# Score operands rebuilt: q packed as high and low halves, k high duplicated, separate k low buffer, with semaphores, fill schedule and score matmuls reworked

A Trainium2 kernel in raw Bass, reviewed for correctness before it was run.

## The reference

~~~python
import numpy as np
import jax
import jax.numpy as jnp
def _softmax(x, axis=-1):
    return jax.nn.softmax(x, axis=axis)
def _gelu(x):
    return jax.nn.gelu(x, approximate=True)
def _silu(x):
    return jax.nn.silu(x)
def _sigmoid(x):
    return jax.nn.sigmoid(x)
def _layernorm(x, axis=-1, eps=1e-05):
    m = jnp.mean(x, axis=axis, keepdims=True)
    v = jnp.var(x, axis=axis, keepdims=True)
    return (x - m) / jnp.sqrt(v + eps)
def _scatter_add(tgt, idx, src, axis=0):
    return tgt.at[idx].add(src)
def _segment_sum(src, seg, n):
    return jax.ops.segment_sum(src, seg, n)
kernel_name = 'mk_seq_postln_d1_jaxref_r4_f3922a'
def setup_inputs(seed: int=0):
    np.random.seed(seed)
    _w = jnp.asarray
    def _L0_attn_setup():
        import jax, jax.numpy as jnp
        import numpy as np
        B, SEQ, EMBED, HEADS = (1, 1024, 1024, 16)
        HEAD_DIM = EMBED // HEADS
        ROT = 64
        MASKED_BIAS = -1000000000.0
        def _rotate_every_two(x):
            x1 = x[..., ::2]
            x2 = x[..., 1::2]
            return jnp.stack((-x2, x1), axis=-1).reshape(x.shape)
        def _apply_rope(x, sin, cos):
            sin = jnp.repeat(sin, 2, axis=-1)[None, :, None, :]
            cos = jnp.repeat(cos, 2, axis=-1)[None, :, None, :]
            return x * cos + _rotate_every_two(x) * sin
        key = jax.random.key(seed)
        ks = jax.random.split(key, 5)
        s = 0.02
        return {'hidden_states': jax.random.normal(ks[0], (B, SEQ, EMBED), jnp.float32), 'w_q': jax.random.normal(ks[1], (EMBED, EMBED), jnp.float32) * s, 'w_k': jax.random.normal(ks[2], (EMBED, EMBED), jnp.float32) * s, 'w_v': jax.random.normal(ks[3], (EMBED, EMBED), jnp.float32) * s, 'w_out': jax.random.normal(ks[4], (EMBED, EMBED), jnp.float32) * s}
    _L0_attn_in = _L0_attn_setup()
    def _L0_ffn_setup():
        import jax, jax.numpy as jnp
        import numpy as np
        key = jax.random.key(seed)
        k1, k2, k3 = jax.random.split(key, 3)
        B, S, D_in, D_out = (4, 512, 1024, 1024)
        x = jax.random.normal(k1, (B, S, D_in), dtype=jnp.float32)
        weight = jax.random.randint(k2, (D_out, D_in), -32, 32, dtype=jnp.int32).astype(jnp.int8)
        scales = (jax.random.uniform(k3, (D_out,), dtype=jnp.float32) * 0.002 + 0.0005).astype(jnp.float16)
        return {'x': x, 'weight': weight, 'scales': scales}
    _L0_ffn_in = _L0_ffn_setup()
    _d = {'L0_attn_hidden_states': _L0_attn_in['hidden_states'], 'L0_attn_w_q': _L0_attn_in['w_q'], 'L0_attn_w_k': _L0_attn_in['w_k'], 'L0_attn_w_v': _L0_attn_in['w_v'], 'L0_attn_w_out': _L0_attn_in['w_out'], 'L0_ffn_weight': _L0_ffn_in['weight'], 'L0_ffn_scales': _L0_ffn_in['scales']}
    _x0 = _d['L0_attn_hidden_states']
    _d['L0_attn_hidden_states'] = jax.random.normal(jax.random.fold_in(jax.random.key(seed), 1), (4, 512, 1024), dtype=_x0.dtype)
    del _x0
    return _d
def reference(L0_attn_hidden_states, L0_attn_w_q, L0_attn_w_k, L0_attn_w_v, L0_attn_w_out, L0_ffn_weight, L0_ffn_scales):
    def _L0_attn_ref(hidden_states, w_q, w_k, w_v, w_out):
        import jax, jax.numpy as jnp
        import numpy as np
        B, SEQ, EMBED, HEADS = (1, 1024, 1024, 16)
        HEAD_DIM = EMBED // HEADS
        ROT = 64
        MASKED_BIAS = -1000000000.0
        def _rotate_every_two(x):
            x1 = x[..., ::2]
            x2 = x[..., 1::2]
            return jnp.stack((-x2, x1), axis=-1).reshape(x.shape)
        def _apply_rope(x, sin, cos):
            sin = jnp.repeat(sin, 2, axis=-1)[None, :, None, :]
            cos = jnp.repeat(cos, 2, axis=-1)[None, :, None, :]
            return x * cos + _rotate_every_two(x) * sin
        Bt, S, E = hidden_states.shape
        q = (hidden_states @ w_q.T).reshape(Bt, S, HEADS, HEAD_DIM)
        k = (hidden_states @ w_k.T).reshape(Bt, S, HEADS, HEAD_DIM)
        v = (hidden_states @ w_v.T).reshape(Bt, S, HEADS, HEAD_DIM)
        inv_freq = 1.0 / 10000.0 ** (jnp.arange(0, ROT, 2, dtype=jnp.float32) / ROT)
        sinusoid = jnp.arange(S, dtype=jnp.float32)[:, None] * inv_freq[None, :]
        sin, cos = (jnp.sin(sinusoid), jnp.cos(sinusoid))
        q = jnp.concatenate([_apply_rope(q[..., :ROT], sin, cos), q[..., ROT:]], axis=-1)
        k = jnp.concatenate([_apply_rope(k[..., :ROT], sin, cos), k[..., ROT:]], axis=-1)
        q = q.transpose(0, 2, 1, 3).astype(jnp.float32)
        k = k.transpose(0, 2, 1, 3).astype(jnp.float32)
        v = v.transpose(0, 2, 1, 3)
        scores = jnp.einsum('bhqd,bhkd->bhqk', q, k)
        causal = jnp.tril(jnp.ones((S, S), dtype=bool))[None, None]
        scores = jnp.where(causal, scores, MASKED_BIAS)
        scores = scores / jnp.sqrt(jnp.float32(HEAD_DIM))
        attn = jax.nn.softmax(scores, axis=-1).astype(v.dtype)
        out = jnp.einsum('bhqk,bhkd->bhqd', attn, v)
        out = out.transpose(0, 2, 1, 3).reshape(Bt, S, E)
        return out @ w_out.T
    def _L0_ffn_ref(x, weight, scales):
        import jax, jax.numpy as jnp
        import numpy as np
        w_dequant = weight.astype(jnp.float32) * scales.astype(jnp.float32)[:, None]
        return jnp.einsum('bsi,oi->bso', x, w_dequant)
    x = L0_attn_hidden_states
    x = _layernorm(x + _L0_attn_ref(x, L0_attn_w_q, L0_attn_w_k, L0_attn_w_v, L0_attn_w_out), axis=-1)
    x = _layernorm(x + _L0_ffn_ref(x, L0_ffn_weight, L0_ffn_scales), axis=-1)
    return x
_drawn_inputs = setup_inputs
def setup_inputs(seed=0):
    import zlib
    import numpy as np
    out = dict(_drawn_inputs(seed))
    spreads = {}
    factors = {}
    for name, (base, spread) in spreads.items():
        noise = np.random.default_rng([zlib.crc32(name.encode()), seed]).standard_normal(out[name].shape)
        drawn = base * np.exp(spread * noise) if base else spread * noise
        out[name] = jnp.asarray(drawn.astype(out[name].dtype))
    for name, factor in factors.items():
        out[name] = (out[name] * factor).astype(out[name].dtype)
    return out
~~~

## The kernel before

This version passed the check below.

Parts that the change does not touch are left out, as marked.

~~~python
from contextlib import ExitStack
import concourse.bass as bass
from concourse import mybir
F32 = mybir.dt.float32
F32R = mybir.dt.float32r
F16 = mybir.dt.float16
I8 = mybir.dt.int8
I32 = mybir.dt.int32
ACT = mybir.ActivationFunctionType
ALU = mybir.AluOpType
P = 128
BATCHES, SEQ, EMBED = 4, 512, 1024
HEADS, HEAD_DIM = 16, 64
GROUPS = 4
GROUP_HEADS = HEADS // GROUPS
TOK_TILES = SEQ // P
E_TILES = EMBED // P
TASKS = TOK_TILES * GROUP_HEADS
UNIT = 1024
G_UNITS, WO_UNITS, W8_UNITS, X_UNITS = 6, 8, 8, 4
HALF = EMBED // 2
SCALE = float(HEAD_DIM) ** -0.5
MASKED = -1.0e30
EPS = 1e-05
QKU, VU = 4, 2
ROUNDS = 2 * (4 + 2)
PAIRS = TASKS // 2
UNITS = TASKS // 4
STEPS = TASKS + 4
def layer_program(nc, x_units, x_rows, w_units, w8_units, scales, cos_table, sin_table, out):
    ctx = ExitStack()
    with ctx:
        def sb(name, shape, dt=F32):
            return ctx.enter_context(nc.sbuf_tensor(name, shape, dt))
        def pb(name):
            return ctx.enter_context(nc.psum_tensor(name, [P, 512], F32))
        def sem(name):
            return ctx.enter_context(nc.semaphore(name))
        w_raw = [sb(f"w_raw{i}", [P, UNIT]) for i in range(2)]
        w_hi = [sb(f"w_hi{i}", [P, UNIT], F32R) for i in range(4)]
        w_lo = [sb(f"w_lo{i}", [P, UNIT], F32R) for i in range(4)]
        x_hi = sb("x_hi", [P, E_TILES, SEQ], F32R)
        x_lo = sb("x_lo", [P, E_TILES, SEQ], F32R)
        ot_hi = sb("ot_hi", [P, TOK_TILES, E_TILES, P], F32R)
        ot_lo = sb("ot_lo", [P, TOK_TILES, E_TILES, P], F32R)
        y = [sb(f"y{t}", [P, EMBED]) for t in range(TOK_TILES)]
        k_st = sb("k_st", [P, GROUP_HEADS, SEQ], F32R)
        q_st = sb("q_st", [P, GROUP_HEADS, 2, SEQ], F32R)
        qk_raw = [sb(f"qk_raw{u}", [P, SEQ]) for u in range(QKU)]
        w8_words = [raw[:, :].bitcast(I32) for raw in qk_raw]
        w8 = [words.bitcast(I8).rearrange("p (u c) -> p u c", u=2) for words in w8_words]
        qk_swap = [sb(f"qk_swap{i}", [P, SEQ]) for i in range(2)]
        cos_sb = sb("cos_sb", [P, SEQ])
        sin_sb = sb("sin_sb", [P, SEQ])
        v_sb = sb("v_sb", [P, TOK_TILES, GROUP_HEADS, 2 * HEAD_DIM], F32R)
        prob = [sb(f"prob{i}", [P, SEQ]) for i in range(3)]
        pt_hi = [sb(f"pt_hi{i}", [P, TOK_TILES, 2 * P], F32R) for i in range(2)]
        pt_lo = [sb(f"pt_lo{i}", [P, TOK_TILES, 2 * P], F32R) for i in range(2)]
        o_part = sb("o_part", [P, 2 * P])
        o_sum = sb("o_sum", [P, 2 * P])
        mask = sb("mask", [P, SEQ])
        ident = sb("ident", [P, P])
        scale_sb = sb("scale_sb", [P, EMBED])
# ... lines 64 to 74 left out
        u_ps = [pb("u_ps0"), pb("u_ps1")]
        s_ps = [pb("s_ps0"), pb("s_ps1")]
        t_ps = [pb("t_ps0"), pb("t_ps1")]
        o_ps = [pb("o_ps0"), pb("o_ps1")]
        op_ps = [s_ps + u_ps, t_ps + o_ps]
        w_loaded = [sem(f"w_loaded{i}") for i in range(2)]
        x_loaded = [sem(f"x_loaded{x}") for x in range(X_UNITS)]
        y_loaded = [sem(f"y_loaded{t}") for t in range(TOK_TILES)]
        stored = [sem(f"stored{t}") for t in range(TOK_TILES)]
        swapped = [sem(f"swapped{i}") for i in range(2)]
        tables_loaded = sem("tables_loaded")
        w8_loaded = sem("w8_loaded")
        consts_ready = sem("consts_ready")
        consts_step = sem("consts_step")
        scale_ready = sem("scale_ready")
        w_hi_ready, w_ready = sem("w_hi_ready"), sem("w_ready")
        x_hi_ready, x_ready, x_used = sem("x_hi_ready"), sem("x_ready"), sem("x_used")
        qk_done, v_done = sem("qk_done"), sem("v_done")
        qk_evacuated = sem("qk_evacuated")
        sin_mul, cos_mul, roped = sem("sin_mul"), sem("cos_mul"), sem("roped")
        qk_hi_ready, q_ready, k_ready = sem("qk_hi_ready"), sem("q_ready"), sem("k_ready")
        q_lo_ready = sem("q_lo_ready")
        v_hi_ready, v_ready = sem("v_hi_ready"), sem("v_ready")
        s_done, max_done, exp_done = sem("s_done"), sem("max_done"), sem("exp_done")
        t_done, pt_hi_ready, pt_ready = sem("t_done"), sem("pt_hi_ready"), sem("pt_ready")
        rec_done, norm_done = sem("rec_done"), sem("norm_done")
        pv_done, o_part_ready, o_sum_done = sem("pv_done"), sem("o_part_ready"), sem("o_sum_done")
        ot_hi_ready, ot_ready = sem("ot_hi_ready"), sem("ot_ready")
        wo_slot_free, op_done, op_added = sem("wo_slot_free"), sem("op_done"), sem("op_added")
        stats_done, mv_done, ve_done = sem("stats_done"), sem("mv_done"), sem("ve_done")
        rstd_ready, x1_done = sem("rstd_ready"), sem("x1_done")
        x1tt_done, x1t_hi_ready, x1t_ready = sem("x1tt_done"), sem("x1t_hi_ready"), sem("x1t_ready")
        w8_ready, w8_free, ffn_done = sem("w8_ready"), sem("w8_free"), sem("ffn_done")
        z_mul, z_added, z_done = sem("z_mul"), sem("z_added"), sem("z_done")
        block = ctx.enter_context(nc.Block())
        def f32(ap):
            return ap.bitcast(F32)
        def task(tau):
            i = TOK_TILES - 1 - 2 * (tau // PAIRS) - tau % 2
            return i, tau // 2 % GROUP_HEADS, P * (i + 1)
        def unit_tiles(w):
            return slice(2, 4) if w < UNITS // 2 else slice(0, 2)
        def v_parts(tiles, part):
            blocks = v_sb[:, tiles, :, :].rearrange("p t (a j) (c d) -> p (t a) (j c) d", j=2, c=2)
            return blocks[:, :, 0:4:3, :] if part == "hi" else blocks[:, :, 1:3, :]
        def head_rows(j):
            return slice(j * HEAD_DIM, (j + 1) * HEAD_DIM), slice(j * 2 * P, (j + 1) * 2 * P)
        def g_pos(m, tails):
            return m * G_UNITS + tails * WO_UNITS
        def wo_pos(groups, b):
            return groups * G_UNITS + b * WO_UNITS
        G_SLOT = [0, 1, 0, 1, 2, 3]
        SPLIT_STEP = {2: 4, 3: 7, 4: 8, 5: 11}
        AHEAD_STEP = {0: 13, 1: 16}
        ROUND_STEP = {13: [(0, 0)], 14: [(0, 1)], 15: [(1, 0), (1, 1)], 16: [(2, 0)], 17: [(2, 1)], 18: [(3, 0), (3, 1)]}
        DOUBLE_STEP = {17: 0, 19: 2}
        W8_ORDER = [0, 4, 1, 5, 2, 3, 6, 7]
        def program(body, tail, prologue, eng):
            prologue()
            with eng.Fori(0, BATCHES - 1) as b:
                with eng.Fori(0, GROUPS - 2) as g:
                    body(b, g, ahead="group")
                body(b, GROUPS - 2, ahead="group", last_x=True)
                body(b, GROUPS - 1, ahead="wo", new_x=True)
                tail(b, b * GROUPS + (GROUPS + 1))
            last = BATCHES - 1
            with eng.Fori(0, GROUPS - 2) as g:
                body(last, g, ahead="group")
            body(last, GROUPS - 2, ahead="wo")
            body(last, GROUPS - 1, ahead=None, fill=False)
            tail(last, BATCHES * GROUPS)
        @block.sync
        def _(sp):
            def load_w(row, pos, unit, wait=True):
                i = unit % 2
                if wait:
# ... lines 151 to 155 left out
            def swap_qk(m, u):
                sp.wait_ge(qk_evacuated, m * QKU + (u + 1))
                for q in range(4):
                    sp.dma_start(qk_swap[u % 2][32 * q:32 * q + 32, :],
                                  qk_raw[u][32 * (q ^ 1):32 * (q ^ 1) + 32, :]).then_inc(swapped[u % 2], 16)
            def loads(g, m, tails, ahead):
                def unit(k):
# ... lines 163 to 179 left out
            def prologue():
# ... lines 181 to 190 left out
                sp.wait_ge(x_ready, X_UNITS)
            def body(b, g, ahead, fill=True, new_x=False, last_x=False):
                n = b * GROUPS + g
                m, tails = n + 1, b
# ... lines 195 to 202 left out
            def tail(b, groups):
                for w in range(2, WO_UNITS):
                    if w == 4:
                        sp.wait_ge(q_ready, groups * GROUP_HEADS)
                        sp.wait_ge(consts_ready, 1)
                        sp.wait_ge(k_ready, groups * GROUP_HEADS)
                        sp.wait_ge(consts_ready, 1)
                        for i in range(QKU):
# ... lines 211 to 223 left out
        def _(pool):
            def split_lo(pos, loads, unit, slot):
                pool.wait_ge(w_hi_ready, pos + 1)
                nc.gpsimd.tensor_tensor(w_lo[slot][:, :], w_raw[unit % 2][:, :], f32(w_hi[slot][:, :]),
                                        ALU.subtract).then_inc(w_ready, 1)
            def rotate(m, u):
                pool.wait_ge(swapped[u % 2], (m * 2 + u // 2 + 1) * 64)
# ... lines 231 to 240 left out
            def x_low(b, x):
                pool.wait_ge(x_hi_ready, b * X_UNITS + (x + 1))
                nc.gpsimd.tensor_tensor(x_lo[:, 2 * x:2 * x + 2, :],
                                        y[x][:, :].rearrange("p (e s) -> p e s", e=2),
                                        f32(x_hi[:, 2 * x:2 * x + 2, :]), ALU.subtract).then_inc(x_ready, 1)
            def group(b, m, tails, ahead_m, ahead, last_x):
                for s in range(STEPS + 2):
# ... lines 248 to 257 left out
            def prologue():
# ... lines 259 to 271 left out
                group(0, 0, 0, 1, "group", False)
            def body(b, g, ahead, fill=True, new_x=False, last_x=False):
                n = b * GROUPS + g
                group(b, n + 1 if fill else None, b, n + 2, ahead, last_x)
# ... lines 276 to 296 left out
        def _(act):
            def copy(dst, src):
                return nc.scalar.activation(dst, src, ACT.Copy)
            def split_hi(loads, unit, slot):
                act.wait_ge(w_loaded[unit % 2], (loads + 1) * 16)
                copy(w_hi[slot][:, :], w_raw[unit % 2][:, :]).then_inc(w_hi_ready, 1)
            def g_loads(m, tails, k):
                return m * (G_UNITS // 2) + tails * (WO_UNITS // 2) + k // 2
            def split_g(m, tails, k):
                if not (isinstance(m, int) and m == 0 and k in (0, 1, 4, 5)):
                    if k < 4:
                        act.wait_ge(qk_done, m * QKU + (k - 1))
                    else:
                        act.wait_ge(v_done, m * VU)
                split_hi(g_loads(m, tails, k), k, G_SLOT[k])
            def split_x(b, x):
                if not isinstance(b, int) or b > 0:
                    if x < X_UNITS - 1:
                        act.wait_ge(x_used, (b * GROUPS - 1) * 3 + (x + 1))
                    else:
                        act.wait_ge(v_done, b * GROUPS * VU)
                act.wait_ge(x_loaded[x], b * 16 + 16)
                copy(x_hi[:, 2 * x:2 * x + 2, :], y[x][:, :].rearrange("p (e s) -> p e s", e=2))\
                    .then_inc(x_hi_ready, 1)
            def evacuate_qk(m, u):
                act.wait_ge(qk_done, m * QKU + (u + 1))
                if u >= 2:
                    act.wait_ge(roped, m * QKU + (u - 1))
                elif not (isinstance(m, int) and m == 0):
                    act.wait_ge(q_ready, m * GROUP_HEADS)
                    act.wait_ge(k_ready, m * GROUP_HEADS)
                copy(qk_raw[u][:, :], u_ps[u % 2][:, :]).then_inc(qk_evacuated, 1)
            def qk_round(m, u, j):
                act.wait_ge(roped, m * QKU + (u + 1))
                if not (isinstance(m, int) and m == 0):
                    act.wait_ge(s_done, m * TASKS - (4 if u < 2 else 0))
                rows, head = head_rows(j)[0], u // 2 * 2 + j
                if u % 2 == 0:
                    for to in (rows, head_rows(1 - j)[0]):
                        copy(q_st[to, head, 0, :], qk_raw[u][rows, :]).then_inc(qk_hi_ready, 1)
                else:
                    copy(k_st[rows, head, :], qk_raw[u][rows, :]).then_inc(qk_hi_ready, 1)
            def q_low_double(m, u):
                for j in range(2):
                    act.wait_ge(q_lo_ready, m * GROUP_HEADS + (u + j + 1))
                    copy(q_st[head_rows(1 - j)[0], u + j, 1, :], f32(q_st[head_rows(j)[0], u + j, 1, :]))\
                        .then_inc(q_ready, 1)
            def v_round(m, v):
                act.wait_ge(v_done, m * VU + (v + 1))
                if not (isinstance(m, int) and m == 0):
                    act.wait_ge(pv_done, m * PAIRS + ((4 if v == 0 else 8) - PAIRS))
                tiles = slice(2, 4) if v == 0 else slice(0, 2)
                copy(v_parts(tiles, "hi"), u_ps[v][:, :].rearrange("p (a j d) -> p a j d", j=2, d=HEAD_DIM))\
                    .then_inc(v_hi_ready, 1)
            def exponentiate(n, tau):
                i, j, w = task(tau)
                act.wait_ge(max_done, n * TASKS * 2 + 2 * (tau + 1))
                nc.scalar.activation(prob[tau % 3][:, 0:w], prob[tau % 3][:, 0:w], ACT.Exp,
                                     bias=neg_max[:, tau % 2:tau % 2 + 1], scale=-1.0,
                                     accum_out=row_sum[:, tau % 2:tau % 2 + 1]).then_inc(exp_done, 1)
            def pt_round(n, tau):
                i, p = task(tau)[0], tau // 2
                act.wait_ge(t_done, n * TASKS + (tau + 1))
                if p >= 2 and tau % 2 == 0:
                    act.wait_ge(pv_done, n * PAIRS + (p - 1))
                copy(pt_hi[p % 2][:, 0:i + 1, i % 2 * P:i % 2 * P + P],
                     t_ps[tau % 2][:, 0:(i + 1) * P].rearrange("p (k q) -> p k q", q=P)).then_inc(pt_hi_ready, 1)
            def o_move(n, w):
                act.wait_ge(pv_done, n * PAIRS + (2 * w + 2))
                for j in range(2):
                    rows, cols = head_rows(j)
                    copy(o_part[rows, :], o_ps[w % 2][head_rows(1 - j)[0], cols]).then_inc(o_part_ready, 1)
            def ot_round(g, n, w):
                act.wait_ge(o_sum_done, n * UNITS * 2 + (2 * w + 2))
                act.wait_ge(consts_ready, 1)
                copy(ot_hi[:, unit_tiles(w), bass.ds(g * 2 + w % 2, 1), :].rearrange("p t e q -> p t (e q)"),
                     o_sum[:, :].rearrange("p (t q) -> p t q", q=P)).then_inc(ot_hi_ready, 1)
            def group(n, b, g, m, tails, ahead_m, ahead, last_x):
                for s in range(STEPS + 2):
                    if m is not None and s % 3 == 0 and 1 <= s // 3 <= QKU:
                        evacuate_qk(m, s // 3 - 1)
                    if n is not None and 2 <= s < TASKS + 2:
                        pt_round(n, s - 2)
                    if n is not None and s < TASKS:
                        exponentiate(n, s)
                    if n is not None and s >= 8 and s % 4 == 0:
                        o_move(n, (s - 8) // 4)
                    if n is not None and s >= 9 and s % 4 == 1:
                        ot_round(g, n, (s - 9) // 4)
                    for k, at in SPLIT_STEP.items():
                        if at == s and m is not None:
                            split_g(m, tails, k)
                    for k, at in AHEAD_STEP.items():
                        if at == s and ahead == "group":
                            split_g(ahead_m, tails, k)
                        if at == s and ahead == "wo":
                            act.wait_ge(qk_done, ahead_m * QKU + (k - 1))
                            split_hi(g_loads(ahead_m, tails, k), k, k)
                    if m is not None and s == 16:
                        v_round(m, 0)
                    if m is not None:
                        for u, j in ROUND_STEP.get(s, []):
                            qk_round(m, u, j)
                    if m is not None and s in DOUBLE_STEP:
                        q_low_double(m, DOUBLE_STEP[s])
                    if last_x and s >= 17 and s - 17 < X_UNITS:
                        split_x(b + 1, s - 17)
                    if m is not None and s == STEPS:
                        v_round(m, 1)
            def prologue():
                split_g(0, 0, 0)
                split_x(0, 0)
                split_x(0, 1)
                split_g(0, 0, 1)
                split_x(0, 2)
                split_x(0, 3)
                group(None, 0, 0, 0, 0, 1, "group", False)
                act.wait_ge(tables_loaded, 48)
                copy(scale_sb[:, :], scale_raw).then_inc(scale_ready, 1)
            def body(b, g, ahead, fill=True, new_x=False, last_x=False):
                n = b * GROUPS + g
                group(n, b, g, n + 1 if fill else None, b, n + 2, ahead, last_x)
            def tail(b, groups):
                for w in range(2, WO_UNITS):
                    if w < 4:
                        act.wait_ge(v_done, groups * VU)
                    elif w < 7:
                        act.wait_ge(wo_slot_free, b * 5 + (w - 3))
                    else:
                        act.wait_ge(op_done, b * 8 + 4)
                    split_hi(groups * (G_UNITS // 2) + b * (WO_UNITS // 2) + w // 2, w, w % 4)
                def int8_weights(f):
                    if f % 4 < 2:
                        act.wait_ge(wo_slot_free, b * 5 + (f % 4 + 4))
                    else:
                        act.wait_ge(op_done, b * 8 + 8)
                    act.wait_ge(w8_loaded, b * 64 + 64)
                    slot = w_hi[f] if f < 4 else w_lo[f - 4]
                    copy(slot[:, :], w8[f // 2][:, f % 2, :]).then_inc(w8_ready, 1)
                def x1t_round(t):
                    for k in range(2):
                        act.wait_ge(x1tt_done, b * 8 + (2 * t + k + 1))
                        copy(ot_hi[:, t, 4 * k:4 * k + 4, :], u_ps[k][:, :].rearrange("p (e q) -> p e q", e=4))\
                            .then_inc(x1t_hi_ready, 1)
                for f in W8_ORDER[:4]:
# ... lines 442 to 444 left out
                    int8_weights(f)
                for t in range(1, TOK_TILES):
                    x1t_round(t)
                if groups is not BATCHES * GROUPS:
                    for k in range(2):
                        act.wait_ge(ffn_done, b * 8 + 7)
                        split_hi(groups * (G_UNITS // 2) + (b + 1) * (WO_UNITS // 2) + k // 2, k, k)
            program(body, tail, prologue, act)
        @block.vector
        def _(dve):
            def x_low(x):
                dve.wait_ge(x_hi_ready, x + 1)
                nc.vector.tensor_tensor(x_lo[:, 2 * x:2 * x + 2, :],
                                        y[x][:, :].rearrange("p (e s) -> p e s", e=2),
                                        f32(x_hi[:, 2 * x:2 * x + 2, :]), ALU.subtract).then_inc(x_ready, 1)
            def k_low(m, u, j):
                rows, other, head = head_rows(j)[0], head_rows(1 - j)[0], u // 2 * 2 + j
                dve.wait_ge(qk_hi_ready, m * ROUNDS + (ROUNDS // 2 * (u // 2) + 4 + j + 1))
                nc.vector.tensor_tensor(k_st[other, head, :], qk_raw[u][rows, :], f32(k_st[rows, head, :]),
                                        ALU.subtract).then_inc(k_ready, 1)
            def q_low(m, u, j):
                rows, head = head_rows(j)[0], u + j
                dve.wait_ge(qk_hi_ready, m * ROUNDS + (ROUNDS // 2 * (u // 2) + 2 * j + 1))
                nc.vector.tensor_tensor(q_st[rows, head, 1, :], qk_raw[u][rows, :],
                                        f32(q_st[rows, head, 0, :]), ALU.subtract).then_inc(q_lo_ready, 1)
            def v_low(m, v):
                tiles = slice(2, 4) if v == 0 else slice(0, 2)
                dve.wait_ge(v_hi_ready, m * VU + (v + 1))
                nc.vector.tensor_tensor(v_parts(tiles, "lo"),
                                        u_ps[v][:, :].rearrange("p (a j d) -> p a j d", j=2, d=HEAD_DIM),
                                        f32(v_parts(tiles, "hi")), ALU.subtract).then_inc(v_ready, 1)
            def row_max(n, tau):
                w = task(tau)[2]
                dve.wait_ge(s_done, n * TASKS + (tau + 1))
                nc.vector.memset(turn[:, tau % 2:tau % 2 + 1], 0.0).then_inc(max_done, 1)
                dve.wait_ge(consts_ready, 1)
                nc.vector.tensor_tensor_reduce(out=prob[tau % 3][:, 0:w], in0=s_ps[tau % 2][:, 0:w],
                                               in1=mask[:, SEQ - w:SEQ], scale=-SCALE, scalar=3.0e38,
                                               op0=ALU.add, op1=ALU.min,
                                               accum_out=neg_max[:, tau % 2:tau % 2 + 1]).then_inc(max_done, 1)
            def normalise_p(n, tau):
                dve.wait_ge(exp_done, n * TASKS + (tau + 1))
                w, col = task(tau)[2], slice(tau % 2, tau % 2 + 1)
                nc.vector.reciprocal(row_rec[:, col], row_sum[:, col]).then_inc(rec_done, 1)
                dve.wait_ge(rec_done, n * TASKS + (tau + 1))
                nc.vector.tensor_scalar(prob[tau % 3][:, 0:w], prob[tau % 3][:, 0:w], row_rec[:, col], None,
                                        ALU.mult).then_inc(norm_done, 1)
            def pt_low(n, tau):
                i, p = task(tau)[0], tau // 2
                block = (slice(None), slice(0, i + 1), slice(i % 2 * P, i % 2 * P + P))
                dve.wait_ge(pt_hi_ready, n * TASKS + (tau + 1))
                nc.vector.tensor_tensor(pt_lo[p % 2][block],
                                        t_ps[tau % 2][:, 0:(i + 1) * P].rearrange("p (k q) -> p k q", q=P),
                                        f32(pt_hi[p % 2][block]), ALU.subtract).then_inc(pt_ready, 1)
            def o_add(n, w):
                if w >= 1:
                    dve.wait_ge(ot_ready, n * UNITS + w)
                dve.wait_ge(o_part_ready, n * UNITS * 2 + (2 * w + 2))
                for j in range(2):
                    rows, cols = head_rows(j)
                    nc.vector.tensor_tensor(o_sum[rows, :], o_ps[w % 2][rows, cols], o_part[rows, :], ALU.add)\
                        .then_inc(o_sum_done, 1)
            def ot_low(g, n, w):
                block = (slice(None), unit_tiles(w), bass.ds(g * 2 + w % 2, 1), slice(None))
                dve.wait_ge(ot_hi_ready, n * UNITS + (w + 1))
                dve.wait_ge(o_sum_done, n * UNITS * 2 + (2 * w + 2))
                nc.vector.tensor_tensor(ot_lo[block].rearrange("p t e q -> p t (e q)"),
                                        o_sum[:, :].rearrange("p (t q) -> p t q", q=P),
                                        f32(ot_hi[block].rearrange("p t e q -> p t (e q)")), ALU.subtract)\
                    .then_inc(ot_ready, 1)
            def group(n, b, g, m, last_x):
                for s in range(STEPS + 2):
                    if n is not None and s < TASKS:
                        row_max(n, s)
                    if n is not None and 1 <= s <= TASKS:
                        normalise_p(n, s - 1)
                    if n is not None and 2 <= s < TASKS + 2:
                        pt_low(n, s - 2)
                    if n is not None and s >= 8 and s % 4 == 0:
                        o_add(n, (s - 8) // 4)
                    if n is not None and s >= 9 and s % 4 == 1:
                        ot_low(g, n, (s - 9) // 4)
                    if m is not None and s == 16:
                        v_low(m, 0)
                    if m is not None:
                        for u, j in ROUND_STEP.get(s - 1, []):
                            (q_low if u % 2 == 0 else k_low)(m, u, j)
                    if m is not None and s == STEPS:
                        v_low(m, 1)
            def prologue():
                for x in range(X_UNITS):
                    x_low(x)
                group(None, 0, 0, 0, False)
            def body(b, g, ahead, fill=True, new_x=False, last_x=False):
                n = b * GROUPS + g
                group(n, b, g, n + 1 if fill else None, last_x)
            def tail(b, groups):
                def half_stats(t, h, seen):
                    nc.vector.bn_stats(stats[:, t, 6 * h:6 * h + 6], y[t][:, h * HALF:(h + 1) * HALF])\
                        .then_inc(stats_done, 1)
                def row_stats(which, t, stats_seen):
                    dve.wait_ge(stats_done, b * 16 + stats_seen)
                    nc.vector.memset(turn[:, 2 + t:3 + t], 0.0).then_inc(mv_done, 1)
                    nc.vector.bn_aggr(mean_var[:, t, :], stats[:, t, :]).then_inc(mv_done, 1)
                    dve.wait_ge(mv_done, b * 16 + 2 * (4 * which + t + 1))
                    nc.vector.tensor_scalar(var_eps[:, t:t + 1], mean_var[:, t, 1:2], EPS, None, ALU.add)\
                        .then_inc(ve_done, 1)
                def normalise(which, t, ready):
                    dve.wait_ge(rstd_ready, b * 8 + (4 * which + t + 1))
                    nc.vector.tensor_scalar(y[t][:, :], y[t][:, :], mean_var[:, t, 0:1], rstd[:, t:t + 1],
                                            ALU.subtract, ALU.mult).then_inc(ready, 1)
                def x1t_low(t):
                    for k in range(2):
                        dve.wait_ge(x1t_hi_ready, b * 8 + (2 * t + k + 1))
                        nc.vector.tensor_tensor(ot_lo[:, t, 4 * k:4 * k + 4, :],
                                                u_ps[k][:, :].rearrange("p (e q) -> p e q", e=4),
                                                f32(ot_hi[:, t, 4 * k:4 * k + 4, :]), ALU.subtract)\
                            .then_inc(x1t_ready, 1)
                for q in range(2 * TOK_TILES):
                    h, t = q // TOK_TILES, q % TOK_TILES
                    if h == 0:
                        dve.wait_ge(y_loaded[t], b * 16 + 16)
                    cols = slice(h * HALF, (h + 1) * HALF)
                    dve.wait_ge(op_done, b * 8 + (q + 1))
                    nc.vector.tensor_tensor(y[t][:, cols], op_ps[h][t][:, :], y[t][:, cols], ALU.add)\
                        .then_inc(op_added, 1)
                    dve.wait_ge(op_added, b * 8 + (q + 1))
                    half_stats(t, h, None)
                    if h == 1:
# ... lines 574 to 578 left out
                normalise(0, TOK_TILES - 1, x1_done)
                dve.wait_ge(scale_ready, 1)
                for t in range(TOK_TILES):
                    for h in range(2):
                        q = 2 * t + h + 1
                        cols = slice(h * HALF, (h + 1) * HALF)
                        dve.wait_ge(ffn_done, b * 8 + q)
                        nc.vector.tensor_tensor(z_mul_sb[h][:, :], t_ps[h][:, :], scale_sb[:, cols], ALU.mult)\
                            .then_inc(z_mul, 1)
                        dve.wait_ge(z_mul, b * 8 + q)
                        nc.vector.tensor_tensor(y[t][:, cols], z_mul_sb[h][:, :], y[t][:, cols], ALU.add)\
                            .then_inc(z_added, 1)
                        dve.wait_ge(z_added, b * 8 + q)
                        half_stats(t, h, None)
                        if h == 0 and t + 1 < TOK_TILES:
# ... lines 594 to 600 left out
        def _(pe):
# ... lines 602 to 620 left out
            def project_v(m, tails, v, half, e):
                t = (2 if v == 0 else 0) + half
                if e % 4 == 0 and half == 0 and v == 0:
                    pe.wait_ge(w_ready, g_pos(m, tails) + (5 + e // 4))
                if e == 0 and half == 0:
                    pe.wait_ge(qk_evacuated, m * QKU + (3 + v))
                width = GROUP_HEADS * HEAD_DIM
                slot, cols = 2 + e // 4, slice((e % 4) * width, (e % 4 + 1) * width)
                tok = slice(t * P, (t + 1) * P)
                mm = three(u_ps[v][:, half * width:(half + 1) * width], x_hi[:, e, tok], x_lo[:, e, tok],
                           w_hi[slot][:, cols], w_lo[slot][:, cols],
                           e == 0 and half == 0, e == E_TILES - 1 and half == 1)
# ... lines 633 to 643 left out
                return pieces
            def piece_range(s):
                u, third = s // 3, s % 3
                if u < QKU:
                    cut = [0, 3, 6, 8]
                    return u * 8 + cut[third], u * 8 + cut[third + 1]
                first = 8 * QKU + 4 * (s - 3 * QKU)
                return first, first + 4
            def scores(n, tau):
                i, j, w = task(tau)
                if tau % 4 == 0 and tau < PAIRS:
                    pe.wait_ge(q_ready, n * GROUP_HEADS + (tau // 2 + 2))
                    pe.wait_ge(k_ready, n * GROUP_HEADS + (tau // 2 + 2))
                if tau >= 2:
                    pe.wait_ge(max_done, n * TASKS * 2 + 2 * (tau - 1))
                tok, bank = slice(i * P, (i + 1) * P), s_ps[tau % 2][:, 0:w]
                nc.tensor.matmul(bank, q_st[:, j, 1, tok], k_st[:, j, 0:w], start=True, stop=False)
                nc.tensor.matmul(bank, q_st[:, j, 0, tok], k_st[:, j, 0:w], start=False, stop=True)\
                    .then_inc(s_done, 1)
            def transpose_p(n, tau):
                i = task(tau)[0]
                if tau >= 2:
                    pe.wait_ge(pt_ready, n * TASKS + (tau - 1))
                pe.wait_ge(norm_done, n * TASKS + (tau + 1))
                for k in range(i + 1):
                    mm = nc.tensor.transpose(t_ps[tau % 2][:, k * P:(k + 1) * P],
                                             prob[tau % 3][:, k * P:(k + 1) * P], ident[:, :])
                mm.then_inc(t_done, 1)
            def weigh_values(n, p):
                i, j, _ = task(2 * p)
                w = p // 2
                if p == 0:
                    pe.wait_ge(v_ready, n * VU + VU)
# ... lines 677 to 680 left out
                for k in range(i + 1):
                    q = slice(0 if k < i else P, 2 * P)
                    nc.tensor.matmul(o[:, q], v_sb[:, k, j, :], pt_lo[p % 2][:, k, q], start=p % 2 == 0 and k == 0,
                                     stop=False)
                    mm = nc.tensor.matmul(o[:, q], v_sb[:, k, j, :], pt_hi[p % 2][:, k, q],
                                          start=False, stop=k == i and p % 2 == 1)
                mm.then_inc(pv_done, 1)
            def group(n, b, m, tails, new_x_batch):
                pieces = fill_pieces(m, tails, new_x_batch) if m is not None else []
                for s in range(STEPS):
                    late = s == 0 and n is not None and new_x_batch is None
                    if n is not None:
                        if s < TASKS and not late:
                            scores(n, s)
# ... lines 695 to 704 left out
            def prologue():
                pe.wait_ge(consts_ready, 1)
                group(None, 0, 0, 0, 0)
            def body(b, g, ahead, fill=True, new_x=False, last_x=False):
                n = b * GROUPS + g
                group(n, b, n + 1 if fill else None, b, b + 1 if new_x else None)
# ... lines 711 to 763 left out
def kernel(**inputs):
# ... lines 765 to 806 left out
    args = [nc.dram_tensor(k, v.shape, mybir.dt.from_np(v.dtype), kind="ExternalInput").ap()
            for k, v in arrays.items()]
    out = nc.dram_tensor("out", (BATCHES * TOK_TILES, P, EMBED), F32, kind="ExternalOutput").ap()
# ... lines 810 to 813 left out
~~~

## The change

The change drops the q_lo·k_lo term from the scores and computes the remaining three products with one full-height matmul and one 64-row matmul. `q_st` now holds q high in a head's own rows and q low in the other rows. `k_st` holds k high in both halves, and k low moves to a new half-sized buffer `k_lo`. This removes the `q_low_double` copies and the `q_lo_ready` semaphore from ScalarE, frees 4 KiB per partition, and lets the fill rounds be spread differently over the steps.

~~~diff
--- before.py
+++ after.py
@@ -22,9 +22,9 @@
 SCALE = float(HEAD_DIM) ** -0.5
 MASKED = -1.0e30
 EPS = 1e-05
 QKU, VU = 4, 2
-ROUNDS = 2 * (4 + 2)
+ROUNDS = 2 * (2 + 4)
 PAIRS = TASKS // 2
 UNITS = TASKS // 4
 STEPS = TASKS + 4
 def layer_program(nc, x_units, x_rows, w_units, w8_units, scales, cos_table, sin_table, out):
@@ -43,10 +43,11 @@
         x_lo = sb("x_lo", [P, E_TILES, SEQ], F32R)
         ot_hi = sb("ot_hi", [P, TOK_TILES, E_TILES, P], F32R)
         ot_lo = sb("ot_lo", [P, TOK_TILES, E_TILES, P], F32R)
         y = [sb(f"y{t}", [P, EMBED]) for t in range(TOK_TILES)]
+        q_st = sb("q_st", [P, GROUP_HEADS, SEQ], F32R)
         k_st = sb("k_st", [P, GROUP_HEADS, SEQ], F32R)
-        q_st = sb("q_st", [P, GROUP_HEADS, 2, SEQ], F32R)
+        k_lo = sb("k_lo", [P, GROUP_HEADS // 2, SEQ], F32R)
         qk_raw = [sb(f"qk_raw{u}", [P, SEQ]) for u in range(QKU)]
         w8_words = [raw[:, :].bitcast(I32) for raw in qk_raw]
         w8 = [words.bitcast(I8).rearrange("p (u c) -> p u c", u=2) for words in w8_words]
         qk_swap = [sb(f"qk_swap{i}", [P, SEQ]) for i in range(2)]
@@ -92,9 +93,8 @@
         qk_done, v_done = sem("qk_done"), sem("v_done")
         qk_evacuated = sem("qk_evacuated")
         sin_mul, cos_mul, roped = sem("sin_mul"), sem("cos_mul"), sem("roped")
         qk_hi_ready, q_ready, k_ready = sem("qk_hi_ready"), sem("q_ready"), sem("k_ready")
-        q_lo_ready = sem("q_lo_ready")
         v_hi_ready, v_ready = sem("v_hi_ready"), sem("v_ready")
         s_done, max_done, exp_done = sem("s_done"), sem("max_done"), sem("exp_done")
         t_done, pt_hi_ready, pt_ready = sem("t_done"), sem("pt_hi_ready"), sem("pt_ready")
         rec_done, norm_done = sem("rec_done"), sem("norm_done")
@@ -125,10 +125,9 @@
             return groups * G_UNITS + b * WO_UNITS
         G_SLOT = [0, 1, 0, 1, 2, 3]
         SPLIT_STEP = {2: 4, 3: 7, 4: 8, 5: 11}
         AHEAD_STEP = {0: 13, 1: 16}
-        ROUND_STEP = {13: [(0, 0)], 14: [(0, 1)], 15: [(1, 0), (1, 1)], 16: [(2, 0)], 17: [(2, 1)], 18: [(3, 0), (3, 1)]}
-        DOUBLE_STEP = {17: 0, 19: 2}
+        ROUND_STEP = {12: [(0, 0), (0, 1)], 14: [(1, 0)], 15: [(1, 1)], 17: [(2, 0), (2, 1)], 18: [(3, 0), (3, 1)]}
         W8_ORDER = [0, 4, 1, 5, 2, 3, 6, 7]
         def program(body, tail, prologue, eng):
             prologue()
             with eng.Fori(0, BATCHES - 1) as b:
@@ -329,19 +328,12 @@
             def qk_round(m, u, j):
                 act.wait_ge(roped, m * QKU + (u + 1))
                 if not (isinstance(m, int) and m == 0):
                     act.wait_ge(s_done, m * TASKS - (4 if u < 2 else 0))
-                rows, head = head_rows(j)[0], u // 2 * 2 + j
-                if u % 2 == 0:
-                    for to in (rows, head_rows(1 - j)[0]):
-                        copy(q_st[to, head, 0, :], qk_raw[u][rows, :]).then_inc(qk_hi_ready, 1)
-                else:
-                    copy(k_st[rows, head, :], qk_raw[u][rows, :]).then_inc(qk_hi_ready, 1)
-            def q_low_double(m, u):
-                for j in range(2):
-                    act.wait_ge(q_lo_ready, m * GROUP_HEADS + (u + j + 1))
-                    copy(q_st[head_rows(1 - j)[0], u + j, 1, :], f32(q_st[head_rows(j)[0], u + j, 1, :]))\
-                        .then_inc(q_ready, 1)
+                rows, other, head = head_rows(j)[0], head_rows(1 - j)[0], u // 2 * 2 + j
+                for to in ([rows] if u % 2 == 0 else [rows, other]):
+                    place = (q_st if u % 2 == 0 else k_st)[to, head, :]
+                    copy(place, qk_raw[u][rows, :]).then_inc(qk_hi_ready, 1)
             def v_round(m, v):
                 act.wait_ge(v_done, m * VU + (v + 1))
                 if not (isinstance(m, int) and m == 0):
                     act.wait_ge(pv_done, m * PAIRS + ((4 if v == 0 else 8) - PAIRS))
@@ -391,15 +383,13 @@
                             split_g(ahead_m, tails, k)
                         if at == s and ahead == "wo":
                             act.wait_ge(qk_done, ahead_m * QKU + (k - 1))
                             split_hi(g_loads(ahead_m, tails, k), k, k)
-                    if m is not None and s == 16:
+                    if m is not None and s == 17:
                         v_round(m, 0)
                     if m is not None:
                         for u, j in ROUND_STEP.get(s, []):
                             qk_round(m, u, j)
-                    if m is not None and s in DOUBLE_STEP:
-                        q_low_double(m, DOUBLE_STEP[s])
                     if last_x and s >= 17 and s - 17 < X_UNITS:
                         split_x(b + 1, s - 17)
                     if m is not None and s == STEPS:
                         v_round(m, 1)
@@ -456,18 +446,16 @@
                 dve.wait_ge(x_hi_ready, x + 1)
                 nc.vector.tensor_tensor(x_lo[:, 2 * x:2 * x + 2, :],
                                         y[x][:, :].rearrange("p (e s) -> p e s", e=2),
                                         f32(x_hi[:, 2 * x:2 * x + 2, :]), ALU.subtract).then_inc(x_ready, 1)
-            def k_low(m, u, j):
+            def qk_low(m, u, j):
                 rows, other, head = head_rows(j)[0], head_rows(1 - j)[0], u // 2 * 2 + j
-                dve.wait_ge(qk_hi_ready, m * ROUNDS + (ROUNDS // 2 * (u // 2) + 4 + j + 1))
-                nc.vector.tensor_tensor(k_st[other, head, :], qk_raw[u][rows, :], f32(k_st[rows, head, :]),
-                                        ALU.subtract).then_inc(k_ready, 1)
-            def q_low(m, u, j):
-                rows, head = head_rows(j)[0], u + j
-                dve.wait_ge(qk_hi_ready, m * ROUNDS + (ROUNDS // 2 * (u // 2) + 2 * j + 1))
-                nc.vector.tensor_tensor(q_st[rows, head, 1, :], qk_raw[u][rows, :],
-                                        f32(q_st[rows, head, 0, :]), ALU.subtract).then_inc(q_lo_ready, 1)
+                if u % 2 == 0:
+                    hi, lo, seen, ready = q_st[rows, head, :], q_st[other, head, :], j + 1, q_ready
+                else:
+                    hi, lo, seen, ready = k_st[rows, head, :], k_lo[rows, u // 2, :], 2 + 2 * j + 1, k_ready
+                dve.wait_ge(qk_hi_ready, m * ROUNDS + (ROUNDS // 2 * (u // 2) + seen))
+                nc.vector.tensor_tensor(lo, qk_raw[u][rows, :], f32(hi), ALU.subtract).then_inc(ready, 1)
             def v_low(m, v):
                 tiles = slice(2, 4) if v == 0 else slice(0, 2)
                 dve.wait_ge(v_hi_ready, m * VU + (v + 1))
                 nc.vector.tensor_tensor(v_parts(tiles, "lo"),
@@ -523,13 +511,13 @@
                     if n is not None and s >= 8 and s % 4 == 0:
                         o_add(n, (s - 8) // 4)
                     if n is not None and s >= 9 and s % 4 == 1:
                         ot_low(g, n, (s - 9) // 4)
-                    if m is not None and s == 16:
+                    if m is not None and s == 17:
                         v_low(m, 0)
                     if m is not None:
                         for u, j in ROUND_STEP.get(s - 1, []):
-                            (q_low if u % 2 == 0 else k_low)(m, u, j)
+                            qk_low(m, u, j)
                     if m is not None and s == STEPS:
                         v_low(m, 1)
             def prologue():
                 for x in range(X_UNITS):
@@ -655,11 +643,11 @@
                     pe.wait_ge(q_ready, n * GROUP_HEADS + (tau // 2 + 2))
                     pe.wait_ge(k_ready, n * GROUP_HEADS + (tau // 2 + 2))
                 if tau >= 2:
                     pe.wait_ge(max_done, n * TASKS * 2 + 2 * (tau - 1))
-                tok, bank = slice(i * P, (i + 1) * P), s_ps[tau % 2][:, 0:w]
-                nc.tensor.matmul(bank, q_st[:, j, 1, tok], k_st[:, j, 0:w], start=True, stop=False)
-                nc.tensor.matmul(bank, q_st[:, j, 0, tok], k_st[:, j, 0:w], start=False, stop=True)\
+                rows, tok, bank = head_rows(j % 2)[0], slice(i * P, (i + 1) * P), s_ps[tau % 2][:, 0:w]
+                nc.tensor.matmul(bank, q_st[rows, j, tok], k_lo[rows, j // 2, 0:w], start=True, stop=False)
+                nc.tensor.matmul(bank, q_st[:, j, tok], k_st[:, j, 0:w], start=False, stop=True)\
                     .then_inc(s_done, 1)
             def transpose_p(n, tau):
                 i = task(tau)[0]
                 if tau >= 2:
~~~

## The check

The check is the build for the chip, then a run in the instruction-level simulator with its race detector on. The run must end, and the outputs must be finite and agree with the reference within bounds. The ways it can end:

A. it passes
B. a data race: two accesses to the same memory (SBUF, PSUM or DRAM) that nothing orders, a PSUM bank conflict among them
C. a semaphore race: a wait that different increments can meet, or an increment or clear that is not ordered with a wait and can change what the wait sees
D. deadlock or hang: instructions wait on each other for ever, whether the build finds the cycle, the simulator stops, or the run times out
E. NaN or inf turns up in an output or on the way
F. wrong values: finite, but they differ from the reference by more than the check allows
G. a read of memory that was never written or still holds another tile's data, or an access out of bounds
H. the build refuses the kernel: no space, an operand or instruction that the hardware rules do not allow, or a check of the builder such as low-precision accumulation
I. the chip stops the program with an error

## The review, before the run

**Algebra and layout.** Matmul one reads `q_st[rows, j, tok]` and `k_lo[rows, j // 2, 0:w]`, which gives q_hi·k_lo. Matmul two gives q_hi·k_hi + q_lo·k_hi. `qk_low` writes `k_lo[rows, u // 2, :]`, so u=1 fills index 0 and u=3 fills index 1. That matches `j // 2`, and `head_rows(j % 2)` matches the rows. Every half is written before use. Dropping lo·lo is harmless numerically.

**Build.** `q_st` shrinks from 16 to 8 KiB and `k_lo` adds 4 KiB per partition. The 64-row operands start together at partition 0 or 64. Both inputs of each subtraction share a start partition. Outputs stay F32R.

**Counts of `qk_hi_ready`.** ACT increments per group as follows: (0,0) 1; (0,1) 2; (1,0) 3, 4; (1,1) 5, 6; (2,0) 7; (2,1) 8; (3,0) 9, 10; (3,1) 11, 12. `ROUNDS` is 12. DVE waits for 1, 2, 3, 5, 7, 8, 9, 11. Each wait covers the high part in `rows` that the subtraction reads. None covers 12, the last `other` copy.

**Overwriting q and k of the running group.** `s_done` at m*16-4 covers tau 0 to 11, the last users of heads 0 and 1. m*16 covers heads 2 and 3. DVE's writes to `k_lo` and `q_st[other]` inherit this through `qk_hi_ready`. Safe.

**PE reading k_st's duplicate half.**
- Heads 0 and 2: copies 4 and 10 lie below the DVE waits 5 and 11 that stand behind `k_ready`.
- Head 1: first read at tau=2, after `max_done` of `row_max(n,0)`. DVE issues that after its wait for 11, so copy 6 is covered.
- Head 3: copy 12 is read at tau=6, which waits for `row_max(n,4)`. That follows `normalise_p(n,2)` and its `exp_done` wait, and ACT issues that exponential after copy 12. Ordered, though only indirectly.

**Deadlock.** ACT step 12 needs `roped` m*4+1, which `evacuate_qk(m,2)` already required at step 9. Steps 14 and 15 need m*4+2, which `evacuate_qk(m,3)` required at step 12. `s_done` through tau 11 is implied by `exponentiate(n,12)`. `v_round(m,0)` and `v_low(m,0)` move together to step 17. No cycle appears.

**qk_raw reuse in the tail: the least trusted place.** SP loads int8 weights into `w8_words`, a bitcast of `qk_raw`, after `sp.wait_ge(q_ready, groups * GROUP_HEADS)` and `sp.wait_ge(k_ready, groups * GROUP_HEADS)`. Before the change, ACT raised `q_ready` in `q_low_double` at step 19, after every `qk_raw` copy. The wait therefore ordered ACT's reads before the DMA.

Now DVE raises both semaphores. For b=0, groups=5 and the waits are for 20. The twentieth `k_ready` comes from `qk_low(4,3,1)`, which waits for `qk_hi_ready` 4*12+11 = 59. ACT's sixtieth operation, `copy(place, qk_raw[u][rows, :])` with `place` in `k_st[other, 3, :]`, still reads `qk_raw[3]` rows 64 to 127. Nothing SP has waited for includes it.

The two `consts_ready` waits are one-time constants. The Wo slot waits shown reach back only to ACT's splits at steps 13 and 16, while this copy is at step 18. The copy and the fourth int8 DMA are thus an unordered read and write in tails b=0, 1 and 2. The last tail has no fill in its preceding group, which adds time between the two but no order.

By timing, the ACT copy takes about 0.6 µs, roughly as long as the DVE subtraction, and the DMA has its own latency. Real corruption is unlikely, so values would probably be right. A detector that follows ordering would still report it. The omitted SP lines could hold a further wait, but none is visible.

`evacuate_qk` also relies on `q_ready` and `k_ready`, but only before it writes `qk_raw[0]` and `qk_raw[1]`, whose copies 1 to 6 those waits cover, so it is safe.

**Semaphore ownership.** `q_ready` is now raised by DVE only, `k_ready` by DVE and `qk_hi_ready` by ACT, so no wait has mixed producers.

Chances: A 17%, B 72%, C 2%, D 3%, E 1%, F 2%, G 1%, H 2%, I 0%.

Forecast: B

## The result

The version failed with a data race.

~~~text
RaceCondition: Single-core race (core 0)
WRITE(qk_raw3) without proper synchronization with prior op READ(qk_raw3) which is Activation instruction #303, but this WRITE is only synchronized with Activation instructions through #302. The current op is SDMA packets on HWDGE queue of SP (qSPDynamicHW) engines 0,1,2,3,4,5,6,7,8,9,10,11,12,13,14,15 (#132 on engine 0).
Prior Instruction I-2283 : ACT Activation out=[dt.float32r@k_st_set+1536:[[2048, 64], [1, 512]]] in=[dt.float32@qk_raw3_set+32768:[[512, 64], [1, 512]], 0, 1, 0] func=ActivationFunctionType.Copy  update:S[qk_hi_ready]++1
Current Instruction I-439 :  SP DMACopy out=[dt.int32@qk_raw3_set:[[512, 128], [1, 512]]] in=[dt.int32@w8_units_set+196608:[[512, 128], [1, 512]]] queue=qSPDynamicHW mode=Copy oob_is_err=True cce_op=AluOpType.bypass single_packet=False ant_dge_precooked=True  update:S[w8_loaded]+=16
~~~

## The repair

A later version passed the same check. Against the failing version:

~~~diff
--- before.py
+++ after.py
@@ -446,19 +446,19 @@
                 dve.wait_ge(x_hi_ready, x + 1)
                 nc.vector.tensor_tensor(x_lo[:, 2 * x:2 * x + 2, :],
                                         y[x][:, :].rearrange("p (e s) -> p e s", e=2),
                                         f32(x_hi[:, 2 * x:2 * x + 2, :]), ALU.subtract).then_inc(x_ready, 1)
             def qk_low(m, u, j):
                 rows, other, head = head_rows(j)[0], head_rows(1 - j)[0], u // 2 * 2 + j
                 if u % 2 == 0:
                     hi, lo, seen, ready = q_st[rows, head, :], q_st[other, head, :], j + 1, q_ready
                 else:
-                    hi, lo, seen, ready = k_st[rows, head, :], k_lo[rows, u // 2, :], 2 + 2 * j + 1, k_ready
+                    hi, lo, seen, ready = k_st[rows, head, :], k_lo[rows, u // 2, :], 2 + 2 * j + 2, k_ready
                 dve.wait_ge(qk_hi_ready, m * ROUNDS + (ROUNDS // 2 * (u // 2) + seen))
                 nc.vector.tensor_tensor(lo, qk_raw[u][rows, :], f32(hi), ALU.subtract).then_inc(ready, 1)
             def v_low(m, v):
                 tiles = slice(2, 4) if v == 0 else slice(0, 2)
                 dve.wait_ge(v_hi_ready, m * VU + (v + 1))
                 nc.vector.tensor_tensor(v_parts(tiles, "lo"),
                                         u_ps[v][:, :].rearrange("p (a j d) -> p a j d", j=2, d=HEAD_DIM),
                                         f32(v_parts(tiles, "hi")), ALU.subtract).then_inc(v_ready, 1)
             def row_max(n, tau):
~~~

## Why

**The fault.** `qk_raw[3]` has two lives: the fill group reads k from it, and the batch tail then has SP load int8 weights over the same bytes through `w8_words`. SP guards the second life with `sp.wait_ge(q_ready, groups * GROUP_HEADS)` and `sp.wait_ge(k_ready, groups * GROUP_HEADS)`. After the change, the increments that satisfy those waits no longer follow the last read of `qk_raw[3]`.

**The copy.** The message names an ACT copy with output offset 1536 in `k_st` (head 3, partition 0) and input offset 32768 in `qk_raw3` (64 × 512, so partition 64). That is `qk_round(m, 3, 1)` in its second pass, `to = other`: the twelfth high copy of a group. The DMA source offset 196608 is 3 × 128 × 512, the fourth int8 load.

**The trip.**
- The ACT prologue issues 6 split copies, 24 instructions in `group`, and 1 scale copy: 31.
- A steady group issues 68: 16 `pt_round`, 16 `exponentiate`, 8 `o_move`, 4 `ot_round`, 4 evacuations, 6 splits, 12 high copies and 2 `v_round`. The group with `last_x` issues 4 more.
- After n=0, 1, 2 the count is 31 + 204 + 4 = 239.
- In n=3 the copy is followed by two `o_move`, one `v_round` and one `ot_round`, so it is number 239 + 64 = 303.

This is the group with m=4, just before the tail b=0 with `groups` = 5.

**The arithmetic.** SP waits for 20 on both semaphores.
- The twentieth `q_ready` needs `qk_hi_ready` at 4*12 + 6 + 2 = 56.
- The twentieth `k_ready` comes from `qk_low(4, 3, 1)`, with `seen` = 2 + 2*1 + 1 = 5, so it needs 48 + 6 + 5 = 59.
- Value 59 is the copy to `rows`, #302. The copy to `other` raises it to 60 and is #303.

That is the message's "only synchronized with Activation instructions through #302".

**Why the old version passed.** `k_low` waited for `4 + j + 1`, which for u=3, j=1 is the twelfth copy. In addition, the twentieth `q_ready` was raised by ACT itself in `q_low_double` at step 19, behind every high copy. The change removed both orderings: duplication moved from q to k, and the subtraction waited only for the half it reads.

**The repair.** One expression changes, `2 + 2 * j + 1` to `2 + 2 * j + 2`. The last `k_ready` now waits for 48 + 6 + 6 = 60, so it follows #303 and SP's wait covers it. This is a real ordering edge, not a silenced check. It cannot block: ACT issues the second copy straight after the first, with no wait between them.

Of the four `qk_low` calls it affects, only u=3, j=1 matters for this race. The other duplicates (copies 4, 6 and 10) already lay below 59. As a side effect, `k_ready` for a head now also covers the duplicate half of `k_st` that PE reads, which for heads 1 and 3 it had not covered before; the review traced their order through `row_max` and, for head 3, `exponentiate`.

`ROUNDS` keeps the value 12. `ROUND_STEP`, the move of `v_round` and `v_low` to step 17, and the two score matmuls have no part in the fault and remain in the passing version.

**Not settled.** The run stopped at this report. Whether the tails b=1 and b=2 would also be reported, as the same arithmetic implies, and whether any value would have been wrong, was not run.

## On a chip

Harm on a chip is possible but unlikely: if the int8 load landed before the copy had read rows 64 to 127, the high duplicate of head 3's k would hold numbers made from weight bits and that head's scores would be wrong. By the Trainium skill's ScalarE and VectorE timings the 512-element copy takes about 0.61 µs and the DVE subtraction that releases SP about 0.69 µs, and its DMA page adds about 0.6 µs before the first byte, so the copy should finish first, though nothing enforces it. No chip run is shown.

## The review in hindsight

The review was right on letter, buffer, instructions and semaphore value. The deciding step was counting `qk_hi_ready` copy by copy and setting the list against DVE's waits: "None covers 12, the last `other` copy". It then asked who else relied on `k_ready`, and followed it past PE to SP's int8 loads, where the "twentieth `k_ready`" needs only 59 while the reader of `qk_raw[3]` is the sixtieth increment.

It also asked what had supplied the order before the change, and found that `q_ready` had moved from ACT to DVE. The old `k_low` wait had covered the twelfth copy as well; the review does not mention this, but it does not affect the conclusion.

Its claim that the PE reads of the duplicate halves were ordered, for heads 1 and 3 indirectly, is consistent with the report, which names only the DMA write. Its claim for the tails b=1 and b=2 is the same arithmetic but was not run.

## What to carry to other kernels

When a change moves a semaphore's increment to another engine, or lowers the count its producer waits for, list every waiter on that semaphore, including those that use it only to know that a buffer is free. For each, check that the increment follows every read of that buffer, not just the data its name promises. When one producer step becomes several copies from the same source, the release has to cover every copy, even if the next consumer needs only the first.
